# Full two-phase kernel: convolution branch, then gated message layer and graph layer, with hand-placed semaphores and split float32r matmuls

A Trainium2 kernel in raw Bass, reviewed for correctness before it was run.

## The reference

~~~python
import numpy as np
import jax
import jax.numpy as jnp
def _softmax(x, axis=-1):
    return jax.nn.softmax(x, axis=axis)
def _gelu(x):
    return jax.nn.gelu(x, approximate=True)
def _silu(x):
    return jax.nn.silu(x)
def _sigmoid(x):
    return jax.nn.sigmoid(x)
def _layernorm(x, axis=-1, eps=1e-5):
    m = jnp.mean(x, axis=axis, keepdims=True)
    v = jnp.var(x, axis=axis, keepdims=True)
    return (x - m) / jnp.sqrt(v + eps)
def _scatter_add(tgt, idx, src, axis=0):
    return tgt.at[idx].add(src)
def _segment_sum(src, seg, n):
    return jax.ops.segment_sum(src, seg, n)
kernel_name = 'mk_adj_resnorm_d2_adj_256_c4acf1'
def setup_inputs(seed: int = 0):
    np.random.seed(seed)
    _w = jnp.asarray
    def _rec_inputs():
        import jax
        import jax.numpy as jnp
        _gk = jax.random.key(seed)
        x = 7.22e-05 + 1 * jax.random.normal(jax.random.fold_in(_gk, 1), (128, 128, 256), jnp.float32)
        _a = jax.random.bernoulli(jax.random.fold_in(_gk, 2), 0.03125, (128, 128, 128))
        _a = jnp.logical_or(_a, jnp.swapaxes(_a, -1, -2))
        _a = jnp.logical_or(_a, jnp.eye(128, dtype=bool))
        _af = _a.astype(jnp.float32)
        adj = _af
        return x, adj
    x, adj = _rec_inputs()
    def _L0_gnn_setup():
        import jax, jax.numpy as jnp
        import numpy as np
        from jax import lax
        DIM = 256
        EPS = 1e-05
        def _bn(h, g, b, m, v):
            scale = g / jnp.sqrt(v + EPS)
            return h * scale[None, :, None] + (b - m * scale)[None, :, None]
        def _conv1d(h, w, pad):
            return lax.conv_general_dilated(h, w, window_strides=(1,), padding=[(pad, pad)], dimension_numbers=('NCH', 'OIH', 'NCH'))
        key = jax.random.key(seed)
        ks = jax.random.split(key, 16)
        bs, n, d = (16, 2048, DIM)
        s = 0.05
        return {'x': jax.random.normal(ks[0], (bs, n, d), jnp.float32), 'mask': jnp.ones((bs, n, n), jnp.float32), 'w_se': jax.random.normal(ks[1], (3, d), jnp.float32) * s, 'b_se': jnp.zeros((3,), jnp.float32), 'conv1_w': jax.random.normal(ks[2], (d, d, 1), jnp.float32) * s, 'bn1_g': jnp.ones((d,), jnp.float32), 'bn1_b': jnp.zeros((d,), jnp.float32), 'bn1_m': jnp.zeros((d,), jnp.float32), 'bn1_v': jnp.ones((d,), jnp.float32), 'conv2_w': jax.random.normal(ks[3], (d, d, 17), jnp.float32) * s, 'bn2_g': jnp.ones((d,), jnp.float32), 'bn2_b': jnp.zeros((d,), jnp.float32), 'bn2_m': jnp.zeros((d,), jnp.float32), 'bn2_v': jnp.ones((d,), jnp.float32), 'w_msg': jax.random.normal(ks[4], (d, d), jnp.float32) * s, 'b_msg': jnp.zeros((d,), jnp.float32), 'w_ih': jax.random.normal(ks[5], (3 * d, 2 * d), jnp.float32) * s, 'b_ih': jnp.zeros((3 * d,), jnp.float32), 'w_hh': jax.random.normal(ks[6], (3 * d, d), jnp.float32) * s, 'b_hh': jnp.zeros((3 * d,), jnp.float32)}
    _L0_gnn_all = _L0_gnn_setup()
    _L0_gnn_in = {k: v for k, v in _L0_gnn_all.items() if k in ('w_se', 'b_se', 'conv1_w', 'bn1_g', 'bn1_b', 'bn1_m', 'bn1_v', 'conv2_w', 'bn2_g', 'bn2_b', 'bn2_m', 'bn2_v', 'w_msg', 'b_msg', 'w_ih', 'b_ih', 'w_hh', 'b_hh', )}
    del _L0_gnn_all
    def _L1_gnn_setup():
        import jax, jax.numpy as jnp
        import numpy as np
        key = jax.random.key(seed)
        k1, k2, k3, k4 = jax.random.split(key, 4)
        B, N, F_in, F_out = (8, 2048, 256, 256)
        x = jax.random.normal(k1, (B, N, F_in), dtype=jnp.float32)
        adj = jax.random.uniform(k2, (B, N, N), dtype=jnp.float32)
        stdv = 1.0 / np.sqrt(F_out)
        weight = jax.random.uniform(k3, (F_in, F_out), dtype=jnp.float32, minval=-stdv, maxval=stdv)
        bias = jax.random.uniform(k4, (F_out,), dtype=jnp.float32, minval=-stdv, maxval=stdv)
        return {'x': x, 'adj': adj, 'weight': weight, 'bias': bias}
    _L1_gnn_all = _L1_gnn_setup()
    _L1_gnn_in = {k: v for k, v in _L1_gnn_all.items() if k in ('weight', 'bias', )}
    del _L1_gnn_all
    return {
        "x": x,
        "adj": adj,
        "L0_gnn_w_se": _L0_gnn_in["w_se"],
        "L0_gnn_b_se": _L0_gnn_in["b_se"],
        "L0_gnn_conv1_w": _L0_gnn_in["conv1_w"],
        "L0_gnn_bn1_g": _L0_gnn_in["bn1_g"],
        "L0_gnn_bn1_b": _L0_gnn_in["bn1_b"],
        "L0_gnn_bn1_m": _L0_gnn_in["bn1_m"],
        "L0_gnn_bn1_v": _L0_gnn_in["bn1_v"],
        "L0_gnn_conv2_w": _L0_gnn_in["conv2_w"],
        "L0_gnn_bn2_g": _L0_gnn_in["bn2_g"],
        "L0_gnn_bn2_b": _L0_gnn_in["bn2_b"],
        "L0_gnn_bn2_m": _L0_gnn_in["bn2_m"],
        "L0_gnn_bn2_v": _L0_gnn_in["bn2_v"],
        "L0_gnn_w_msg": _L0_gnn_in["w_msg"],
        "L0_gnn_b_msg": _L0_gnn_in["b_msg"],
        "L0_gnn_w_ih": _L0_gnn_in["w_ih"],
        "L0_gnn_b_ih": _L0_gnn_in["b_ih"],
        "L0_gnn_w_hh": _L0_gnn_in["w_hh"],
        "L0_gnn_b_hh": _L0_gnn_in["b_hh"],
        "L1_gnn_weight": _L1_gnn_in["weight"],
        "L1_gnn_bias": _L1_gnn_in["bias"],
    }
def reference(x, adj, L0_gnn_w_se, L0_gnn_b_se, L0_gnn_conv1_w, L0_gnn_bn1_g, L0_gnn_bn1_b, L0_gnn_bn1_m, L0_gnn_bn1_v, L0_gnn_conv2_w, L0_gnn_bn2_g, L0_gnn_bn2_b, L0_gnn_bn2_m, L0_gnn_bn2_v, L0_gnn_w_msg, L0_gnn_b_msg, L0_gnn_w_ih, L0_gnn_b_ih, L0_gnn_w_hh, L0_gnn_b_hh, L1_gnn_weight, L1_gnn_bias):
    import jax
    import jax.numpy as jnp
    def _L0_gnn_ref(x, mask, w_se, b_se, conv1_w, bn1_g, bn1_b, bn1_m, bn1_v, conv2_w, bn2_g, bn2_b, bn2_m, bn2_v, w_msg, b_msg, w_ih, b_ih, w_hh, b_hh):
        import jax, jax.numpy as jnp
        import numpy as np
        from jax import lax
        DIM = 256
        EPS = 1e-05
        def _bn(h, g, b, m, v):
            scale = g / jnp.sqrt(v + EPS)
            return h * scale[None, :, None] + (b - m * scale)[None, :, None]
        def _conv1d(h, w, pad):
            return lax.conv_general_dilated(h, w, window_strides=(1,), padding=[(pad, pad)], dimension_numbers=('NCH', 'OIH', 'NCH'))
        d = x.shape[-1]
        xc = jnp.transpose(x, (0, 2, 1))
        h = _bn(_conv1d(xc, conv1_w, 0), bn1_g, bn1_b, bn1_m, bn1_v)
        h = jax.nn.relu(h)
        h = _bn(_conv1d(h, conv2_w, 8), bn2_g, bn2_b, bn2_m, bn2_v)
        x_conv = jnp.transpose(jax.nn.relu(h + xc), (0, 2, 1))
        s = x @ w_se.T + b_se
        sq = jnp.sum(s * s, axis=-1)
        dist = sq[:, :, None] + sq[:, None, :] - 2.0 * jnp.einsum('bnd,bmd->bnm', s, s)
        A = jnp.exp(-dist) * mask
        msg = jax.nn.relu(x @ w_msg.T + b_msg)
        x_nmp = jnp.einsum('bnm,bmd->bnd', A, msg)
        x_in = jnp.concatenate([x_conv, x_nmp], axis=-1)
        gi = x_in @ w_ih.T + b_ih
        gh = x @ w_hh.T + b_hh
        gi_r, gi_z, gi_n = (gi[..., :d], gi[..., d:2 * d], gi[..., 2 * d:])
        gh_r, gh_z, gh_n = (gh[..., :d], gh[..., d:2 * d], gh[..., 2 * d:])
        r = jax.nn.sigmoid(gi_r + gh_r)
        z = jax.nn.sigmoid(gi_z + gh_z)
        nn_ = jnp.tanh(gi_n + r * gh_n)
        return (1.0 - z) * nn_ + z * x
    def _L1_gnn_ref(x, adj, weight, bias):
        import jax, jax.numpy as jnp
        import numpy as np
        support = jnp.einsum('bni,io->bno', x, weight)
        out = jnp.einsum('bnm,bmo->bno', adj, support)
        return out + bias
    x = _layernorm(x + _L0_gnn_ref(x, adj, L0_gnn_w_se, L0_gnn_b_se, L0_gnn_conv1_w, L0_gnn_bn1_g, L0_gnn_bn1_b, L0_gnn_bn1_m, L0_gnn_bn1_v, L0_gnn_conv2_w, L0_gnn_bn2_g, L0_gnn_bn2_b, L0_gnn_bn2_m, L0_gnn_bn2_v, L0_gnn_w_msg, L0_gnn_b_msg, L0_gnn_w_ih, L0_gnn_b_ih, L0_gnn_w_hh, L0_gnn_b_hh), axis=-1)
    x = _layernorm(x + _L1_gnn_ref(x, adj, L1_gnn_weight, L1_gnn_bias), axis=-1)
    return x
_drawn_inputs = setup_inputs
def setup_inputs(seed=0):
    import zlib
    import numpy as np
    out = dict(_drawn_inputs(seed))
    spreads = {'L0_gnn_b_se': (0.0, 0.8),
     'L0_gnn_bn1_g': (1.0, 0.2),
     'L0_gnn_bn1_b': (0.0, 0.1),
     'L0_gnn_bn1_m': (0.0, 0.1),
     'L0_gnn_bn1_v': (1.0, 0.537),
     'L0_gnn_bn2_g': (1.0, 0.2),
     'L0_gnn_bn2_b': (0.0, 0.428),
     'L0_gnn_bn2_m': (0.0, 0.316),
     'L0_gnn_bn2_v': (1.0, 0.2),
     'L0_gnn_b_msg': (0.0, 0.1),
     'L0_gnn_b_ih': (0.0, 0.1),
     'L0_gnn_b_hh': (0.0, 0.275)}
    factors = {'L1_gnn_bias': 3.423}
    for name, (base, spread) in spreads.items():
        noise = np.random.default_rng([zlib.crc32(name.encode()), seed]).standard_normal(out[name].shape)
        drawn = base * np.exp(spread * noise) if base else spread * noise
        out[name] = jnp.asarray(drawn.astype(out[name].dtype))
    for name, factor in factors.items():
        out[name] = (out[name] * factor).astype(out[name].dtype)
    return out
~~~

## The kernel

A first version; none has passed the check yet.

The kernel computes both residual layers for 32 groups of four graphs. A first block runs the two convolutions with folded batch norms and stores `x_conv` to DRAM. A second block software-pipelines the distance attention, the GRU gates, both layer norms and the adjacency product over neighbouring groups. Large products run in float32r as three matmuls over rounded high and low parts, to keep nearly fp32 accuracy. Every engine runs its own loop, ordered by counted semaphores.

~~~python
from contextlib import ExitStack
import concourse.bass as bass
from concourse import mybir
F32 = mybir.dt.float32
F32R = mybir.dt.float32r
ALU = mybir.AluOpType
ACT = mybir.ActivationFunctionType
P = 128
KT = 2
D = KT * P
GB = 4
COLS = GB * P
GROUPS = 32
TAPS = 17
PAD = TAPS // 2
PADDED = P + 2 * PAD
EPS = 1e-5
SE = 3
SE_ROWS = 2 * 32 + SE
def wait(engine, semaphore, count):
    if not isinstance(count, int) or count > 0:
        engine.wait_ge(semaphore, count)
def rounded_parts(engine, chain, high, low, value):
    sem, n = chain
    engine.tensor_copy(high, value).then_inc(sem, 1)
    engine.wait_ge(sem, n + 1)
    engine.tensor_tensor(low, value, high.bitcast(F32), ALU.subtract).then_inc(sem, 1)
    return sem, n + 2
def conv_branch(nc, xT, conv1_wT, conv2_wT, bn, x_conv):
    with ExitStack() as ctx:
        def sb(name, shape, dt=F32):
            return ctx.enter_context(nc.sbuf_tensor(name, shape, dt))
        def sem(name):
            return ctx.enter_context(nc.semaphore(name))
        w1 = [sb(f"conv1_{part}", [P, KT, D], F32R) for part in ("high", "low")]
        w2 = [sb(f"conv2_{part}", [P, KT, TAPS, D], F32R) for part in ("high", "low")]
        w1_raw = sb("conv1_raw", [P, KT, D])
        w2_raw = sb("conv2_raw", [P, 2, TAPS * D])
        bn_raw = sb("bn_raw", [P, 8, KT])
        bn_tmp = sb("bn_tmp", [P, 4, KT])
        minus_half = sb("minus_half", [P, 2 * KT])
        scale = sb("bn_scale", [P, 2, KT])
        shift = sb("bn_shift", [P, 2, KT])
        x = [sb(f"cx_{i}", [P, KT, COLS]) for i in range(2)]
        xh = [sb(f"cxh_{i}", [P, KT, COLS], F32R) for i in range(2)]
        xl = [sb(f"cxl_{i}", [P, KT, COLS], F32R) for i in range(2)]
        h = [sb(f"h_{i}", [P, KT, GB, P]) for i in range(2)]
        hh = [sb(f"hh_{i}", [P, KT, GB, PADDED], F32R) for i in range(2)]
        hl = [sb(f"hl_{i}", [P, KT, GB, PADDED], F32R) for i in range(2)]
        z = [sb(f"z_{i}", [P, KT, COLS]) for i in range(2)]
        y = [sb(f"y_{i}", [P, KT, COLS]) for i in range(2)]
        p1 = ctx.enter_context(nc.psum_tensor("p1", [P, KT, COLS], F32))
        p2 = [ctx.enter_context(nc.psum_tensor(f"p2_{i}", [P, KT, COLS], F32)) for i in range(2)]
        s_small = sem("small_loaded")
        s_w2 = sem("conv2_loaded")
        s_w = sem("conv_parts")
        s_bn = sem("bn_chain")
        s_zero = sem("pads_zeroed")
        s_x = [sem(f"cx_loaded_{i}") for i in range(2)]
        s_xh = sem("cx_high")
        s_xl = sem("cx_low")
        s_c1 = sem("conv1_done")
        s_h = sem("h_ready")
        s_hh = sem("hh_ready")
        s_hl = sem("hl_ready")
        s_c2 = sem("conv2_done")
        s_z = sem("z_ready")
        s_y = sem("y_ready")
        s_st = [sem(f"x_conv_stored_{i}") for i in range(2)]
        block = ctx.enter_context(nc.Block())
        @block.sync
        def _(sp):
            sp.dma_start(w1_raw[:], conv1_wT).then_inc(s_small, 16)
            sp.dma_start(bn_raw[:], bn).then_inc(s_small, 16)
            def load(g, i, count):
                sp.dma_start(x[i][:], xT[g].rearrange("k p c -> p k c")).then_inc(s_x[i], 16)
            for g in range(2):
                load(g, g, 1)
            for k in range(KT):
                sp.dma_start(w2_raw[:, k, :], conv2_wT[k]).then_inc(s_w2, 16)
            with sp.Fori(0, GROUPS // 2 - 1) as t:
                for i in range(2):
                    sp.wait_ge(s_z, KT * (2 * t + i + 1))
                    load(2 * t + i + 2, i, None)
        @block.gpsimd
        def _(pool):
            last = None
            for i in range(2):
                for part in (hh[i], hl[i]):
                    for edge in (part[:, :, :, 0:PAD], part[:, :, :, PADDED - PAD:PADDED]):
                        pool.memset(edge.bitcast(F32), 0.0).then_inc(s_zero, 1)
            pool.memset(minus_half[:], -0.5).then_inc(s_bn, 1)
            pool.wait_ge(s_small, 32)
            v = bn_raw[:, 6:8, :]
            pool.tensor_scalar(bn_tmp[:, 0:2, :], v, EPS, None, ALU.add).then_inc(s_bn, 1)
            pool.wait_ge(s_bn, 2)
            pool.tensor_tensor(bn_tmp[:, 2:4, :], bn_tmp[:, 0:2, :],
                               minus_half[:].rearrange("p (a k) -> p a k", a=2), ALU.pow).then_inc(s_bn, 1)
            pool.wait_ge(s_bn, 3)
            pool.tensor_tensor(scale[:], bn_tmp[:, 2:4, :], bn_raw[:, 0:2, :], ALU.mult).then_inc(s_bn, 1)
            pool.wait_ge(s_bn, 4)
            pool.tensor_tensor(bn_tmp[:, 0:2, :], bn_raw[:, 4:6, :], scale[:], ALU.mult).then_inc(s_bn, 1)
            pool.wait_ge(s_bn, 5)
            pool.tensor_tensor(shift[:], bn_raw[:, 2:4, :], bn_tmp[:, 0:2, :], ALU.subtract).then_inc(s_bn, 1)
            def low_part(g, i):
                pool.wait_ge(s_xh, g + 1)
                if not (isinstance(g, int) and g < 2):
                    pool.wait_ge(s_c1, KT * (g - 1))
                pool.tensor_tensor(xl[i][:], x[i][:], xh[i][:].bitcast(F32), ALU.subtract).then_inc(s_xl, 1)
            for g in range(2):
                low_part(g, g)
            with pool.Fori(1, GROUPS // 2) as t:
                for i in range(2):
                    low_part(2 * t + i, i)
        @block.vector
        def _(dve):
            dve.wait_ge(s_small, 32)
            chain = rounded_parts(dve, (s_w, 0), w1[0][:], w1[1][:], w1_raw[:])
            for k in range(KT):
                dve.wait_ge(s_w2, 16 * KT if k == KT - 1 else 16 * KT)
                chain = rounded_parts(dve, chain, w2[0][:, k], w2[1][:, k],
                                      w2_raw[:, k, :].rearrange("p (t o) -> p t o", t=TAPS))
            def split_h(g, i):
                for k in range(KT):
                    dve.wait_ge(s_h, KT * g + k + 1)
                    if not (isinstance(g, int) and g < 2):
                        dve.wait_ge(s_c2, KT * (g - 1))
                    inner = slice(PAD, PAD + P)
                    dve.tensor_copy(hh[i][:, k, :, inner], h[i][:, k]).then_inc(s_hh, 1)
                    dve.wait_ge(s_hh, KT * g + k + 1)
                    dve.tensor_tensor(hl[i][:, k, :, inner], h[i][:, k],
                                      hh[i][:, k, :, inner].bitcast(F32), ALU.subtract).then_inc(s_hl, 1)
            def residual(g, i):
                for k in range(KT):
                    dve.wait_ge(s_c2, KT * g + k + 1)
                    if not (isinstance(g, int) and g < 2):
                        dve.wait_ge(s_y, KT * (g - 1))
                    dve.scalar_tensor_tensor(z[i][:, k, :], p2[i][:, k, :], scale[:, 1, k:k + 1],
                                             x[i][:, k, :], ALU.mult, ALU.add).then_inc(s_z, 1)
            dve.wait_ge(s_bn, 6)
            split_h(0, 0)
            for i in range(2):
                split_h(i + 1, 1 - i)
                residual(i, i)
            with dve.Fori(1, GROUPS // 2 - 1) as t:
                for i in range(2):
                    split_h(2 * t + i + 1, 1 - i)
                    residual(2 * t + i, i)
            split_h(GROUPS - 1, 1)
            residual(GROUPS - 2, 0)
            residual(GROUPS - 1, 1)
        @block.scalar
        def _(act):
            def bn1_relu(g, i):
                for k in range(KT):
                    act.wait_ge(s_c1, KT * g + k + 1)
                    if not (isinstance(g, int) and g < 2):
                        act.wait_ge(s_hl, KT * (g - 1))
                    act.activation(h[i][:, k].rearrange("p b n -> p (b n)"), p1[:, k, :], ACT.Relu,
                                   bias=shift[:, 0, k:k + 1], scale=scale[:, 0, k:k + 1]).then_inc(s_h, 1)
            def bn2_relu_at(t, i, first):
                g = 2 * t + i
                for k in range(KT):
                    act.wait_ge(s_z, KT * g + k + 1)
                    if not first:
                        act.wait_ge(s_st[i], 16 * t)
                    act.activation(y[i][:, k, :], z[i][:, k, :], ACT.Relu,
                                   bias=shift[:, 1, k:k + 1]).then_inc(s_y, 1)
                act.wait_ge(s_y, KT * (g + 1))
                act.dma_start(x_conv[g].rearrange("k p c -> p k c"), y[i][:]).then_inc(s_st[i], 16)
            def high_part(g, i, t):
                act.wait_ge(s_x[i], 16 * (t + 1))
                if not (isinstance(g, int) and g < 2):
                    act.wait_ge(s_c1, KT * (g - 1))
                act.activation(xh[i][:], x[i][:], ACT.Copy).then_inc(s_xh, 1)
            high_part(0, 0, 0)
            act.wait_ge(s_bn, 6)
            bn1_relu(0, 0)
            for i in range(2):
                high_part(i + 1, 1 - i, i)
                bn1_relu(i + 1, 1 - i)
                bn2_relu_at(0, i, True)
            with act.Fori(1, GROUPS // 2 - 1) as t:
                for i in range(2):
                    high_part(2 * t + i + 1, 1 - i, t + i)
                    bn1_relu(2 * t + i + 1, 1 - i)
                    bn2_relu_at(t, i, False)
            high_part(GROUPS - 1, 1, GROUPS // 2 - 1)
            bn1_relu(GROUPS - 1, 1)
            for i in range(2):
                bn2_relu_at(GROUPS // 2 - 1, i, False)
            for i in range(2):
                act.wait_ge(s_st[i], 16 * (GROUPS // 2))
        @block.tensor
        def _(pe):
            def conv1(g, i):
                pe.wait_ge(s_xl, g + 1)
                for o in range(KT):
                    if not (isinstance(g, int) and g < 1):
                        pe.wait_ge(s_h, KT * (g - 1) + o + 1)
                    n = 0
                    for wt, xt in ((w1[0], xh[i]), (w1[0], xl[i]), (w1[1], xh[i])):
                        for k in range(KT):
                            mm = nc.tensor.matmul(p1[:, o, :], wt[:, k, o * P:(o + 1) * P], xt[:, k, :],
                                                  start=n == 0, stop=n == 5)
                            n += 1
                    mm.then_inc(s_c1, 1)
            def conv2(g, i, o):
                if not (isinstance(g, int) and g < 2):
                    pe.wait_ge(s_z, KT * (g - 1))
                pe.wait_ge(s_hl, KT * (g + 1))
                n = 0
                for wt, ht in ((w2[0], hh[i]), (w2[0], hl[i]), (w2[1], hh[i])):
                    for k in range(KT):
                        for t in range(TAPS):
                            mm = nc.tensor.matmul(p2[i][:, o, :].rearrange("p (b n) -> p b n", b=GB),
                                                  wt[:, k, t, o * P:(o + 1) * P],
                                                  ht[:, k, :, t:t + P],
                                                  start=n == 0, stop=n == 6 * TAPS - 1)
                            n += 1
                mm.then_inc(s_c2, 1)
            def step(g, i, more=True):
                conv2(g, i, 0)
                if more:
                    conv1(g + 1, 1 - i)
                conv2(g, i, 1)
            pe.wait_ge(s_w, 2)
            conv1(0, 0)
            pe.wait_ge(s_zero, 8)
            pe.wait_ge(s_w, 2 + 2 * KT)
            for i in range(2):
                step(i, i)
            with pe.Fori(1, GROUPS // 2 - 1) as t:
                for i in range(2):
                    step(2 * t + i, i)
            step(GROUPS - 2, 0)
            step(GROUPS - 1, 1, more=False)
def gated_layer_and_graph_layer(nc, xT, adjT, x_conv, w_seT, w_msgT, w_ihT, w_hhT, w_l1, se_bias,
                                msg_bias, gate_bias, l1_bias, identity, out):
    with ExitStack() as ctx:
        def sb(name, shape, dt=F32):
            return ctx.enter_context(nc.sbuf_tensor(name, shape, dt))
        def sem(name):
            return ctx.enter_context(nc.semaphore(name))
        def bank(name):
            return ctx.enter_context(nc.psum_tensor(name, [P, COLS], F32))
        def pair(name, shape):
            return [sb(f"{name}_{part}", shape, F32R) for part in ("high", "low")]
        w_se = pair("w_se", [P, KT, SE_ROWS])
        w_msg = pair("w_msg", [P, KT, D])
        w_ih = pair("w_ih", [P, 2 * KT, 3 * D])
        w_hh = pair("w_hh", [P, KT, 3 * D])
        w_1 = pair("w_1", [P, KT, D])
        raw = sb("w_raw", [P, 2, 3 * D])
        ident = sb("ident", [P, P])
        bse = sb("se_bias_rows", [P, 1])
        bmsg_raw = sb("bmsg_raw", [P, D])
        bmsg = sb("bmsg", [2, D], F32R)
        bl1 = sb("bl1", [P, D])
        bg_raw = sb("bg_raw", [P, 8, KT])
        bg = sb("bg", [P, 4, KT])
        minus_half = sb("minus_half2", [P, GB])
        eps = sb("eps", [P, GB])
        carrier = sb("wait_carrier", [P, 1])
        x = [sb(f"x_{i}", [P, KT, COLS]) for i in range(2)]
        xp = [pair(f"x{i}", [P, KT, COLS]) for i in range(2)]
        xc = [sb(f"xc_{i}", [P, KT, COLS]) for i in range(2)]
        xcp = pair("xc", [P, KT, COLS])
        adj = sb("adj", [P, COLS])
        adj_o = sb("adj_o", [P, COLS])
        adjp = pair("adj", [P, COLS])
        se = sb("se", [P, COLS])
        left = sb("left", [P, COLS])
        right = sb("right", [P, COLS])
        ones = sb("ones", [P, COLS])
        e = sb("e", [P, COLS])
        a = sb("a", [P, COLS])
        ap = pair("a", [P, COLS])
        msg_sum = sb("msg_sum", [P, KT, COLS])
        msgp = pair("msg", [P, KT, COLS])
        nmpp = pair("nmp", [P, KT, COLS])
        r = sb("r", [P, KT, COLS])
        z = sb("zg", [P, KT, COLS])
        n_in = sb("n_in", [P, KT, COLS])
        n = sb("n", [P, KT, COLS])
        u = sb("u", [P, KT, COLS])
        stats = sb("stats", [P, 2, GB, 6])
        moments = sb("moments", [P, 2, GB, 2])
        rstd = sb("rstd", [P, 2, GB])
        x2 = sb("x2", [P, GB, D])
        x2b = [sb(f"x2b_{i}", [P, GB, D]) for i in range(2)]
        x2p = pair("x2", [P, KT, COLS])
        supp = pair("sup", [P, GB, D])
        y = sb("y2", [P, GB, D])
        res = sb("res", [P, GB, D])
        gate_banks = [bank(f"gate_{i}") for i in range(3)]
        work = [bank(f"work_{i}") for i in range(5)]
        s_load = sem("weights_loaded")
        s_vec = sem("vectors_loaded")
        s_wd = sem("weight_parts")
        s_init = sem("constants_ready")
        s_bg = sem("gate_bias_chain")
        s_x = [sem(f"x_loaded_{i}") for i in range(2)]
        s_xc = [sem(f"xc_loaded_{i}") for i in range(2)]
        s_adj = sem("adj_loaded")
        s_adjo = sem("adj_o_loaded")
        names = {}
        for name in ("x_high", "x_low", "xc_high", "xc_low", "se", "left", "right", "e", "a", "a_high",
                     "a_low", "adj_high", "adj_low", "msg_sum", "msg_high", "msg_low", "nmp_high", "nmp_low",
                     "r_tanh", "r_done", "z_tanh", "z_done", "rn", "n_in", "n_done", "diff", "zdiff", "nx",
                     "u_done", "stats", "moments", "var", "rstd", "x2", "x2b", "x2T_high", "x2T_low",
                     "sup_high", "sup_low", "y", "ystats", "ymoments", "yvar", "yrstd", "res",
                     "pe_se", "pe_msg", "pe_dist", "pe_nmp", "pe_r", "pe_hn", "pe_in", "pe_z",
                     "pe_uT", "pe_x2T", "pe_sup", "pe_out"):
            names[name] = sem("q_" + name)
        S = names
        s_out = sem("out_stored")
        block = ctx.enter_context(nc.Block())
        def steps(engine, step):
            def at(g, i):
                def has(k):
                    return 0 <= k < GROUPS
                step(g, i, g // 2, has(g), has(g + 1), has(g - 1), has(g - 2))
            for g in (-1, 0, 1):
                at(g, g % 2)
            with engine.Fori(1, GROUPS // 2 - 1) as t:
                for i in range(2):
                    step(2 * t + i, i, t, True, True, True, True)
            for g in range(GROUPS - 2, GROUPS + 2):
                at(g, g % 2)
        @block.sync
        def _(sp):
            weights = [(w_msgT, KT, D), (w_seT, KT, SE_ROWS), (w_l1, KT, D),
                       (w_ihT[0:KT * P], KT, 3 * D), (w_ihT[KT * P:], KT, 3 * D), (w_hhT, KT, 3 * D)]
            for dst, src in ((ident, identity), (bse, se_bias), (bmsg_raw, msg_bias), (bl1, l1_bias),
                             (bg_raw, gate_bias)):
                sp.dma_start(dst[:], src).then_inc(s_vec, 16)
            for j, (src, k, m) in enumerate(weights):
                if j:
                    sp.wait_ge(s_wd, 2 * j)
                sp.dma_start(raw[:, :, 0:m], src.rearrange("(k p) m -> p k m", p=P)).then_inc(s_load, 16)
            def step(g, i, t, now, ahead, behind, last):
                if ahead:
                    wait(sp, S["u_done"], KT * g)
                    sp.dma_start(x[1 - i][:], xT[g + 1].rearrange("k p c -> p k c")).then_inc(s_x[1 - i], 16)
                    wait(sp, S["xc_low"], g)
                    sp.dma_start(xc[1 - i][:], x_conv[g + 1].rearrange("k p c -> p k c")).then_inc(s_xc[1 - i], 16)
                    wait(sp, S["a"], g + 1)
                    sp.dma_start(adj[:], adjT[g + 1]).then_inc(s_adj, 16)
                if behind:
                    wait(sp, S["adj_low"], g - 1)
                    sp.dma_start(adj_o[:], adjT[g - 1]).then_inc(s_adjo, 16)
                if last:
                    sp.wait_ge(S["res"], GB * (g - 1))
                    sp.dma_start(out[bass.ts(g - 2, GB)].rearrange("b n d -> n b d"), res[:]).then_inc(s_out, 16)
            steps(sp, step)
            sp.wait_ge(s_out, 16 * GROUPS)
        @block.gpsimd
        def _(pool):
            pool.memset(ones[:], 1.0).then_inc(s_init, 1)
            pool.memset(left[:], 0.0).then_inc(s_init, 1)
            pool.memset(right[:], 0.0).then_inc(s_init, 1)
            pool.memset(minus_half[:], -0.5).then_inc(s_init, 1)
            pool.memset(eps[:], EPS).then_inc(s_init, 1)
            pool.wait_ge(s_init, 5)
            pool.memset(left[64:64 + SE, :], -1.0).then_inc(s_init, 1)
            pool.wait_ge(s_init, 6)
            pool.memset(right[32:32 + SE, :], 1.0).then_inc(s_init, 1)
            pool.wait_ge(s_vec, 16 * 5)
            pool.wait_ge(s_init, 7)
            pool.tensor_tensor(bg[:, 0:2, :], bg_raw[:, 0:2, :], bg_raw[:, 3:5, :], ALU.add).then_inc(s_bg, 1)
            pool.tensor_scalar(bg[:, 2, :], bg_raw[:, 2, :], 1.0, None, ALU.mult).then_inc(s_bg, 1)
            pool.tensor_scalar(bg[:, 3, :], bg_raw[:, 5, :], 1.0, None, ALU.mult).then_inc(s_bg, 1)
            pool.wait_ge(s_bg, 3)
            pool.tensor_scalar(bg[:, 0:2, :], bg[:, 0:2, :], 0.5, None, ALU.mult).then_inc(s_bg, 1)
            pool.wait_ge(s_bg, 4)
            def step(g, i, t, now, ahead, behind, last):
                if now:
                    pool.wait_ge(S["xc_high"], g + 1)
                    pool.tensor_tensor(xcp[1][:], xc[i][:], xcp[0][:].bitcast(F32), ALU.subtract).then_inc(S["xc_low"], 1)
                if behind:
                    pool.wait_ge(S["moments"], GB * g)
                    pool.tensor_tensor(rstd[:, 0, :], moments[:, 0, :, 1], eps[:], ALU.add).then_inc(S["var"], 1)
                    pool.wait_ge(S["var"], g)
                    pool.tensor_tensor(rstd[:, 0, :], rstd[:, 0, :], minus_half[:], ALU.pow).then_inc(S["rstd"], 1)
                if ahead:
                    pool.wait_ge(S["x_high"], g + 2)
                    wait(pool, S["pe_z"], KT * g)
                    pool.tensor_tensor(xp[1 - i][1][:], x[1 - i][:], xp[1 - i][0][:].bitcast(F32), ALU.subtract).then_inc(S["x_low"], 1)
                if last:
                    pool.wait_ge(S["ymoments"], GB * (g - 1))
                    pool.tensor_tensor(rstd[:, 1, :], moments[:, 1, :, 1], eps[:], ALU.add).then_inc(S["yvar"], 1)
                    pool.wait_ge(S["yvar"], g - 1)
                    pool.tensor_tensor(rstd[:, 1, :], rstd[:, 1, :], minus_half[:], ALU.pow).then_inc(S["yrstd"], 1)
                if behind:
                    pool.wait_ge(S["x2"], GB * g)
                    for b in range(GB):
                        pool.tensor_tensor(x2b[1 - i][:, b, :], x2[:, b, :], bl1[:], ALU.add).then_inc(S["x2b"], 1)
                if ahead:
                    pool.wait_ge(S["se"], g + 2)
                    wait(pool, S["pe_dist"], g + 1)
                    pool.tensor_tensor(left[0:SE, :], se[0:SE, :], se[0:SE, :], ALU.add).then_inc(S["left"], 1)
                    pool.tensor_scalar(right[0:SE, :], se[0:SE, :], 1.0, None, ALU.mult).then_inc(S["right"], 1)
                    pool.wait_ge(S["right"], 2 * (g + 1) + 1)
                    pool.tensor_tensor(right[64:64 + SE, :], se[64:64 + SE, :], se[64:64 + SE, :], ALU.mult).then_inc(S["right"], 1)
                    pool.wait_ge(S["right"], 2 * (g + 2))
                if behind:
                    pool.wait_ge(S["adj_high"], g)
                    pool.tensor_tensor(adjp[1][:], adj_o[:], adjp[0][:].bitcast(F32), ALU.subtract).then_inc(S["adj_low"], 1)
            steps(pool, step)
        @block.scalar
        def _(act):
            act.wait_ge(s_vec, 16 * 5)
            act.wait_ge(s_bg, 4)
            def step(g, i, t, now, ahead, behind, last):
                def gate_tanh(k):
                    act.wait_ge(S["pe_r"], KT * g + k + 1)
                    if k == 0:
                        wait(act, S["rn"], KT * g)
                    act.activation(r[:, k, :], gate_banks[k][:], ACT.Tanh, bias=bg[:, 0, k:k + 1], scale=0.5).then_inc(S["r_tanh"], 1)
                def candidate(k):
                    act.wait_ge(S["n_in"], KT * g + k + 1)
                    if k == 0:
                        wait(act, S["nx"], KT * g)
                    act.activation(n[:, k, :], n_in[:, k, :], ACT.Tanh, bias=bg[:, 2, k:k + 1]).then_inc(S["n_done"], 1)
                def z_tanh(k):
                    act.wait_ge(S["pe_z"], KT * g + k + 1)
                    if k == 0:
                        wait(act, S["zdiff"], KT * g)
                    act.activation(z[:, k, :], gate_banks[0 if k == 0 else 2][:], ACT.Tanh, bias=bg[:, 1, k:k + 1], scale=0.5).then_inc(S["z_tanh"], 1)
                if now:
                    act.wait_ge(s_xc[i], 16 * (t + 1))
                    wait(act, S["pe_z"], KT * g)
                    act.activation(xcp[0][:], xc[i][:], ACT.Copy).then_inc(S["xc_high"], 1)
                    gate_tanh(0)
                if ahead:
                    act.wait_ge(s_x[1 - i], 16 * (t + 1 + i))
                    wait(act, S["pe_z"], KT * g)
                    act.activation(xp[1 - i][0][:], x[1 - i][:], ACT.Copy).then_inc(S["x_high"], 1)
                if now:
                    candidate(0)
                    z_tanh(0)
                if behind:
                    for k in range(KT):
                        act.wait_ge(S["pe_x2T"], g)
                        act.activation(x2p[0][:, k, :], work[3 + k][:], ACT.Copy).then_inc(S["x2T_high"], 1)
                if ahead:
                    act.wait_ge(S["pe_se"], g + 2)
                    wait(act, S["left"], 2 * (g + 1))
                    wait(act, S["right"], 2 * (g + 1))
                    act.activation(se[0:SE_ROWS, :], work[2][0:SE_ROWS, :], ACT.Identity, bias=bse[0:SE_ROWS, :]).then_inc(S["se"], 1)
                    for h in range(2):
                        act.wait_ge(S["msg_sum"], KT * (g + 1) + h + 1)
                        act.activation(msgp[0][:, h, :], msg_sum[:, h, :], ACT.Relu).then_inc(S["msg_high"], 1)
                if now:
                    gate_tanh(1)
                if ahead:
                    act.wait_ge(S["pe_dist"], g + 2)
                    act.activation(e[:], work[2][:], ACT.Exp).then_inc(S["e"], 1)
                if behind:
                    act.wait_ge(s_adjo, 16 * g)
                    wait(act, S["pe_out"], g - 1)
                    act.activation(adjp[0][:], adj_o[:], ACT.Copy).then_inc(S["adj_high"], 1)
                    for h in range(2):
                        act.wait_ge(S["pe_sup"], g)
                        act.activation(supp[0][:, 2 * h:2 * h + 2, :].rearrange("p b d -> p (b d)"), work[3 + h][:], ACT.Copy).then_inc(S["sup_high"], 1)
                if now:
                    candidate(1)
                    z_tanh(1)
                if ahead:
                    for k in range(KT):
                        act.wait_ge(S["pe_nmp"], g + 2)
                        act.activation(nmpp[0][:, k, :], work[3 + k][:], ACT.Copy).then_inc(S["nmp_high"], 1)
            steps(act, step)
        @block.vector
        def _(dve):
            dve.wait_ge(s_vec, 16 * 5)
            chain = (s_wd, 0)
            targets = [([p[:] for p in w_msg], D), ([p[:] for p in w_se], SE_ROWS), ([p[:] for p in w_1], D),
                       ([p[:, 0:KT] for p in w_ih], 3 * D), ([p[:, KT:] for p in w_ih], 3 * D), ([p[:] for p in w_hh], 3 * D)]
            for j, (parts, m) in enumerate(targets):
                dve.wait_ge(s_load, 16 * (j + 1))
                chain = rounded_parts(dve, chain, parts[0], parts[1], raw[:, :, 0:m])
            def step(g, i, t, now, ahead, behind, last):
                gate_hn = (1, 2)
                gate_in = (2, 0)
                def reset_and_sum(k):
                    dve.wait_ge(S["r_tanh"], KT * g + k + 1)
                    dve.tensor_scalar(r[:, k, :], r[:, k, :], 0.5, 0.5, ALU.mult, ALU.add).then_inc(S["r_done"], 1)
                    dve.wait_ge(S["r_done"], KT * g + k + 1)
                    dve.wait_ge(S["pe_hn"], KT * g + k + 1)
                    if k == 0:
                        wait(dve, S["n_done"], KT * g)
                    dve.scalar_tensor_tensor(r[:, k, :], gate_banks[gate_hn[k]][:], bg[:, 3, k:k + 1], r[:, k, :], ALU.add, ALU.mult).then_inc(S["rn"], 1)
                    dve.wait_ge(S["rn"], KT * g + k + 1)
                    dve.wait_ge(S["pe_in"], KT * g + k + 1)
                    dve.tensor_tensor(n_in[:, k, :], gate_banks[gate_in[k]][:], r[:, k, :], ALU.add).then_inc(S["n_in"], 1)
                def blend(k, group, i):
                    dve.wait_ge(S["n_done"], KT * group + k + 1)
                    if k == 0:
                        wait(dve, S["pe_uT"], group)
                    dve.tensor_tensor(u[:, k, :], x[i][:, k, :], n[:, k, :], ALU.subtract).then_inc(S["diff"], 1)
                    dve.tensor_tensor(n[:, k, :], x[i][:, k, :], n[:, k, :], ALU.add).then_inc(S["nx"], 1)
                    dve.wait_ge(S["z_tanh"], KT * group + k + 1)
                    dve.tensor_scalar(z[:, k, :], z[:, k, :], 0.5, 0.5, ALU.mult, ALU.add).then_inc(S["z_done"], 1)
                    dve.wait_ge(S["z_done"], KT * group + k + 1)
                    dve.wait_ge(S["diff"], KT * group + k + 1)
                    dve.tensor_tensor(u[:, k, :], z[:, k, :], u[:, k, :], ALU.mult).then_inc(S["zdiff"], 1)
                    dve.wait_ge(S["zdiff"], KT * group + k + 1)
                    dve.wait_ge(S["nx"], KT * group + k + 1)
                    dve.tensor_tensor(u[:, k, :], u[:, k, :], n[:, k, :], ALU.add).then_inc(S["u_done"], 1)
                def norm_stats(which, source, stats_sem, moments_sem, group):
                    for b in range(GB):
                        dve.bn_stats(stats[:, which, b, :], source(b)).then_inc(S[stats_sem], 1)
                    dve.wait_ge(S[stats_sem], GB * (group + 1))
                    dve.memset(carrier[:], 0.0)
                    for b in range(GB):
                        dve.bn_aggr(moments[:, which, b, :], stats[:, which, b, :]).then_inc(S[moments_sem], 1)
                if last:
                    dve.wait_ge(S["pe_out"], g - 1)
                    wait(dve, S["x2b"], GB * (g - 1))
                    wait(dve, S["res"], GB * (g - 2))
                    for h in range(2):
                        dve.tensor_tensor(y[:, 2 * h:2 * h + 2, :].rearrange("p b d -> p (b d)"), work[h][:],
                                          x2b[i][:, 2 * h:2 * h + 2, :].rearrange("p b d -> p (b d)"), ALU.add).then_inc(S["y"], 1)
                    dve.wait_ge(S["y"], 2 * (g - 1))
                    norm_stats(1, lambda b: y[:, b, :], "ystats", "ymoments", g - 2)
                if behind:
                    dve.wait_ge(S["pe_uT"], g)
                    norm_stats(0, lambda b: work[b // 2][:, (b % 2) * D:(b % 2 + 1) * D], "stats", "moments", g - 1)
                if now:
                    reset_and_sum(0)
                if behind:
                    dve.wait_ge(S["rstd"], g)
                    wait(dve, S["pe_x2T"], g - 1)
                    wait(dve, S["x2b"], GB * (g - 1))
                    for b in range(GB):
                        dve.tensor_scalar(x2[:, b, :], work[b // 2][:, (b % 2) * D:(b % 2 + 1) * D],
                                          moments[:, 0, b, 0:1], rstd[:, 0, b:b + 1], ALU.subtract, ALU.mult).then_inc(S["x2"], 1)
                if last:
                    dve.wait_ge(S["yrstd"], g - 1)
                    wait(dve, s_out, 16 * (g - 2))
                    for b in range(GB):
                        dve.tensor_scalar(res[:, b, :], y[:, b, :], moments[:, 1, b, 0:1], rstd[:, 1, b:b + 1],
                                          ALU.subtract, ALU.mult).then_inc(S["res"], 1)
                if now:
                    blend(0, g, i)
                if behind:
                    for k in range(KT):
                        dve.wait_ge(S["x2T_high"], KT * (g - 1) + k + 1)
                        dve.tensor_tensor(x2p[1][:, k, :], work[3 + k][:], x2p[0][:, k, :].bitcast(F32), ALU.subtract).then_inc(S["x2T_low"], 1)
                if ahead:
                    dve.wait_ge(S["pe_msg"], g + 2)
                    wait(dve, S["msg_low"], KT * (g + 1))
                    for h in range(2):
                        dve.tensor_tensor(msg_sum[:, h, :].rearrange("p (b d) -> p b d", b=2),
                                          work[h][:].rearrange("p (b d) -> p b d", b=2),
                                          bmsg_raw[:].unsqueeze(1).to_broadcast([P, 2, D]), ALU.add).then_inc(S["msg_sum"], 1)
                    dve.wait_ge(S["se"], g + 2)
                    wait(dve, S["pe_dist"], g + 1)
                    dve.scalar_tensor_tensor(left[32:32 + SE, :], se[32:32 + SE, :], -1.0, se[32:32 + SE, :], ALU.mult, ALU.mult).then_inc(S["left"], 1)
                    wait(dve, S["pe_nmp"], g + 1)
                    for h in range(2):
                        dve.wait_ge(S["msg_high"], KT * (g + 1) + h + 1)
                        dve.scalar_tensor_tensor(msgp[1][:, h, :], msg_sum[:, h, :], 0.0, msgp[0][:, h, :].bitcast(F32), ALU.max, ALU.subtract).then_inc(S["msg_low"], 1)
                if behind:
                    for h in range(2):
                        dve.wait_ge(S["sup_high"], KT * (g - 1) + h + 1)
                        dve.tensor_tensor(supp[1][:, 2 * h:2 * h + 2, :].rearrange("p b d -> p (b d)"), work[3 + h][:],
                                          supp[0][:, 2 * h:2 * h + 2, :].rearrange("p b d -> p (b d)").bitcast(F32), ALU.subtract).then_inc(S["sup_low"], 1)
                if ahead:
                    dve.wait_ge(S["e"], g + 2)
                    dve.wait_ge(s_adj, 16 * (g + 2))
                    dve.tensor_tensor(a[:], e[:], adj[:], ALU.mult).then_inc(S["a"], 1)
                    dve.wait_ge(S["a"], g + 2)
                    dve.tensor_copy(ap[0][:], a[:]).then_inc(S["a_high"], 1)
                    dve.wait_ge(S["a_high"], g + 2)
                    dve.tensor_tensor(ap[1][:], a[:], ap[0][:].bitcast(F32), ALU.subtract).then_inc(S["a_low"], 1)
                if now:
                    reset_and_sum(1)
                    blend(1, g, i)
                if ahead:
                    for k in range(KT):
                        dve.wait_ge(S["nmp_high"], KT * (g + 1) + k + 1)
                        dve.tensor_tensor(nmpp[1][:, k, :], work[3 + k][:], nmpp[0][:, k, :].bitcast(F32), ALU.subtract).then_inc(S["nmp_low"], 1)
            steps(dve, step)
        @block.tensor
        def _(pe):
            pe.wait_ge(s_wd, 12)
            pe.wait_ge(s_init, 7)
            pe.wait_ge(s_vec, 16 * 5)
            def products(out_, pairs):
                calls = [c for l, r_ in pairs for c in ((l[0], r_[0]), (l[0], r_[1]), (l[1], r_[0]))]
                for j, (l, r_) in enumerate(calls):
                    mm = nc.tensor.matmul(out_, l, r_, start=j == 0, stop=j == len(calls) - 1)
                return mm
            def step(g, i, t, now, ahead, behind, last):
                def weight(w, k, m):
                    return [p[:, k, m * P:(m + 1) * P] for p in w]
                def rows(pair_, k):
                    return [p[:, k, :] for p in pair_]
                def x_terms(m):
                    return [(weight(w_hh, k, m), rows(xp[i], k)) for k in range(KT)]
                def in_terms(m):
                    return ([(weight(w_ih, k, m), rows(xcp, k)) for k in range(KT)]
                            + [(weight(w_ih, KT + k, m), rows(nmpp, k)) for k in range(KT)])
                def gate_r(k):
                    if k == 0:
                        pe.wait_ge(S["xc_low"], g + 1)
                        pe.wait_ge(S["nmp_low"], KT * (g + 1))
                        wait(pe, S["n_in"], KT * g)
                    else:
                        pe.wait_ge(S["rn"], KT * g + 1)
                    products(gate_banks[k][:], x_terms(k) + in_terms(k)).then_inc(S["pe_r"], 1)
                def gate_n(k):
                    if k == 1:
                        pe.wait_ge(S["n_in"], KT * g + 1)
                    else:
                        wait(pe, S["r_tanh"], KT * g)
                    products(gate_banks[1 + k][:], x_terms(2 * KT + k)).then_inc(S["pe_hn"], 1)
                    if k == 1:
                        pe.wait_ge(S["z_tanh"], KT * g + 1)
                    else:
                        wait(pe, S["z_tanh"], KT * g)
                    products(gate_banks[2 * (1 - k)][:], in_terms(2 * KT + k)).then_inc(S["pe_in"], 1)
                def gate_z(k):
                    if k == 0:
                        pe.wait_ge(S["r_tanh"], KT * g + 1)
                    else:
                        pe.wait_ge(S["rn"], KT * g + 2)
                    products(gate_banks[0 if k == 0 else 2][:], x_terms(KT + k) + in_terms(KT + k)).then_inc(S["pe_z"], 1)
                if last:
                    pe.wait_ge(S["sup_low"], KT * (g - 1))
                    pe.wait_ge(S["adj_low"], g - 1)
                    wait(pe, S["msg_sum"], KT * (min(g + 1, GROUPS) if isinstance(g, int) else g + 1))
                    for b in range(GB):
                        cols = slice(b * P, (b + 1) * P)
                        mm = products(work[b // 2][:, (b % 2) * D:(b % 2 + 1) * D],
                                      [([p[:, cols] for p in adjp], [p[:, b, :] for p in supp])])
                    mm.then_inc(S["pe_out"], 1)
                if now:
                    gate_r(0)
                if behind:
                    pe.wait_ge(S["u_done"], KT * g)
                    if last:
                        pe.wait_ge(S["y"], 2 * (g - 1))
                    elif now:
                        pe.wait_ge(S["msg_sum"], KT * (g + 1))
                    for b in range(GB):
                        for k in range(KT):
                            at = (b % 2) * D + k * P
                            mm = nc.tensor.transpose(work[b // 2][:, at:at + P], u[:, k, b * P:(b + 1) * P], ident[:])
                    mm.then_inc(S["pe_uT"], 1)
                if now:
                    gate_n(0)
                    gate_z(0)
                if behind:
                    pe.wait_ge(S["x2"], GB * g)
                    if now:
                        pe.wait_ge(S["nmp_low"], KT * (g + 1))
                    for k in range(KT):
                        for b in range(GB):
                            mm = nc.tensor.transpose(work[3 + k][:, b * P:(b + 1) * P], x2[:, b, k * P:(k + 1) * P], ident[:])
                    mm.then_inc(S["pe_x2T"], 1)
                if ahead:
                    xn = xp[1 - i]
                    pe.wait_ge(S["x_low"], g + 2)
                    wait(pe, S["e"], g + 1)
                    products(work[2][0:SE_ROWS, :], [([p[:, k, :] for p in w_se], rows(xn, k)) for k in range(KT)]).then_inc(S["pe_se"], 1)
                    for b in range(GB):
                        mm = products(work[b // 2][:, (b % 2) * D:(b % 2 + 1) * D],
                                      [([p[:, k, b * P:(b + 1) * P] for p in xn], [p[:, k, :] for p in w_msg]) for k in range(KT)])
                    mm.then_inc(S["pe_msg"], 1)
                if now:
                    gate_r(1)
                if ahead:
                    pe.wait_ge(S["left"], 2 * (g + 2))
                    pe.wait_ge(S["right"], 2 * (g + 2))
                    for b in range(GB):
                        cols = slice(b * P, (b + 1) * P)
                        mm = nc.tensor.matmul(work[2][:, cols], left[0:SE_ROWS, cols], right[0:SE_ROWS, cols], start=True, stop=True)
                    mm.then_inc(S["pe_dist"], 1)
                if behind:
                    pe.wait_ge(S["x2T_low"], KT * g)
                    for b in range(GB):
                        mm = products(work[3 + b // 2][:, (b % 2) * D:(b % 2 + 1) * D],
                                      [([p[:, k, b * P:(b + 1) * P] for p in x2p], [p[:, k, :] for p in w_1]) for k in range(KT)])
                    mm.then_inc(S["pe_sup"], 1)
                if now:
                    gate_n(1)
                    gate_z(1)
                if ahead:
                    pe.wait_ge(S["a_low"], g + 2)
                    pe.wait_ge(S["msg_low"], KT * (g + 2))
                    if behind:
                        pe.wait_ge(S["sup_low"], KT * g)
                    for k in range(KT):
                        for b in range(GB):
                            cols = slice(b * P, (b + 1) * P)
                            d0 = (b % 2) * D + k * P
                            mm = products(work[3 + k][:, cols],
                                          [([p[:, b // 2, d0:d0 + P] for p in msgp], [p[:, cols] for p in ap])])
                    mm.then_inc(S["pe_nmp"], 1)
            steps(pe, step)
def _layouts(inputs):
    import numpy as np
    c = {k: np.asarray(v) for k, v in inputs.items()}
    x, adj = c["x"], c["adj"]
    cols = lambda v: v.reshape(-1, P).T
    norms = [cols(c["L0_gnn_" + name]) for name in ("bn1_g", "bn2_g", "bn1_b", "bn2_b", "bn1_m", "bn2_m", "bn1_v", "bn2_v")]
    gates = [cols(c["L0_gnn_" + name][j * D:(j + 1) * D]) for name in ("b_ih", "b_hh") for j in range(3)]
    gates += [np.zeros_like(gates[0])] * 2
    w_se, b_se = c["L0_gnn_w_se"], c["L0_gnn_b_se"]
    w_seT = np.zeros((D, SE_ROWS), w_se.dtype)
    se_bias = np.zeros((P, 1), b_se.dtype)
    for q in range(3):
        w_seT[:, 32 * q:32 * q + SE] = w_se.T
        se_bias[32 * q:32 * q + SE, 0] = b_se
    return {
        "xT": x.reshape(GROUPS, GB, P, KT, P).transpose(0, 3, 4, 1, 2).reshape(GROUPS, KT, P, COLS),
        "adjT": adj.reshape(GROUPS, GB, P, P).transpose(0, 3, 1, 2).reshape(GROUPS, P, COLS),
        "conv1_wT": c["L0_gnn_conv1_w"][:, :, 0].T.reshape(KT, P, D).transpose(1, 0, 2),
        "conv2_wT": c["L0_gnn_conv2_w"].transpose(1, 2, 0).reshape(KT, P, TAPS * D),
        "bn": np.stack(norms, axis=1),
        "w_seT": w_seT,
        "w_msgT": c["L0_gnn_w_msg"].T,
        "w_ihT": c["L0_gnn_w_ih"].T,
        "w_hhT": c["L0_gnn_w_hh"].T,
        "w_l1": c["L1_gnn_weight"],
        "se_bias": se_bias,
        "msg_bias": np.broadcast_to(c["L0_gnn_b_msg"], (P, D)),
        "gate_bias": np.stack(gates, axis=1),
        "l1_bias": np.broadcast_to(c["L1_gnn_bias"], (P, D)),
        "identity": np.eye(P, dtype=np.float32),
    }
def kernel(**inputs):
    import numpy as np
    import concourse.bacc as bacc
    from concourse.bass_utils import run_bass_kernel_spmd
    nc = bacc.Bacc("TRN2", target_bir_lowering=False, num_devices=1)
    arrays = {name: np.ascontiguousarray(a) for name, a in _layouts(inputs).items()}
    t = {name: nc.dram_tensor(name, a.shape, mybir.dt.from_np(a.dtype), kind="ExternalInput").ap()
         for name, a in arrays.items()}
    out = nc.dram_tensor("out", (GROUPS * GB, P, D), F32, kind="ExternalOutput").ap()
    x_conv = nc.dram_tensor("x_conv", (GROUPS, KT, P, COLS), F32, kind="Internal").ap()
    conv_branch(nc, t["xT"], t["conv1_wT"], t["conv2_wT"], t["bn"], x_conv)
    gated_layer_and_graph_layer(nc, t["xT"], t["adjT"], x_conv, t["w_seT"], t["w_msgT"], t["w_ihT"], t["w_hhT"],
                                t["w_l1"], t["se_bias"], t["msg_bias"], t["gate_bias"], t["l1_bias"],
                                t["identity"], out)
    r = run_bass_kernel_spmd(nc, [arrays], core_ids=[0])
    return r.results[0]["out"]
~~~

## The check

The check is the build for the chip, then a run in the instruction-level simulator with its race detector on. The run must end, and the outputs must be finite and agree with the reference within bounds. The ways it can end:

A. it passes
B. a data race: two accesses to the same memory (SBUF, PSUM or DRAM) that nothing orders, a PSUM bank conflict among them
C. a semaphore race: a wait that different increments can meet, or an increment or clear that is not ordered with a wait and can change what the wait sees
D. deadlock or hang: instructions wait on each other for ever, whether the build finds the cycle, the simulator stops, or the run times out
E. NaN or inf turns up in an output or on the way
F. wrong values: finite, but they differ from the reference by more than the check allows
G. a read of memory that was never written or still holds another tile's data, or an access out of bounds
H. the build refuses the kernel: no space, an operand or instruction that the hardware rules do not allow, or a check of the builder such as low-precision accumulation
I. the chip stops the program with an error

## The review, before the run

**Space.** The conv block needs about 178,320 B per partition and six PSUM banks. The second block needs about 199,640 B and all eight banks. The Trainium skill's SBUF page gives roughly 208 KiB usable, so both fit.

**Conv block.**
- `x[i]` is reloaded after `sp.wait_ge(s_z, KT * (2 * t + i + 1))`. That residual follows conv2, which follows conv1, `s_xl` and `s_xh`, so all three readers are done.
- `xh` and `xl` are rewritten after `s_c1 >= KT*(g-1)`, `h` after `s_hl`, and `hh`/`hl` after `s_c2`.
- `p1` is guarded by `s_h`, `p2` by `s_z`, `z` by `s_y`, and `y` by `s_st[i] >= 16*t`.
- Trips: `split_h` covers 0, 1–2, 3–30 and 31; `residual` covers 0–1, 2–29, 30 and 31. `high_part` for group 31 waits for 256, which is sixteen loads.
- The final `s_st` waits cover every `x_conv` store before the second block reads it.

**Gate banks.** The PE order is r0→0, hn0→1, in0→2, z0→0, r1→1, hn1→2, in1→0, z1→2. Each rewrite waits for its previous reader: `n_in`, `r_tanh`, `z_tanh`, `r_tanh`, `rn`, `n_in`, `z_tanh`, `rn`. All eight counts match.

**Work banks.**
- Banks 0/1 go out, uT, msg. The guards are `msg_sum >= KT*(g+1)`, `y >= 2*(g-1)` and `x2 >= GB*g`.
- Bank 2 alternates se and dist, through `e`, `left` and `right`.
- Banks 3/4 go x2T, sup, nmp, through `nmp_low`, `x2T_low` and `sup_low`. The low-part reader always follows the ACT reader of the same bank, so no two engines share a bank.
- Two groups in one bank run one after the other. By the skill's PSUM page, the second start clears bits and not data, so the finished half survives.

**SBUF reuse.**
- `gate_tanh` waits for `rn`, although the `n_in` op still reads `r`. `gate_r(0)` waits for `n_in >= KT*g` before `pe_r`, which closes it.
- `candidate` waits for `nx` and not `u_done`. DVE has already waited for `pe_uT >= g`, which follows `u_done`, before it issues the next `n_in`.
- `rstd`, `moments`, `x2`, `x2b`, `xp`, `xcp`, `supp` and `adjp` are covered directly or transitively.
- DVE writes `left[32:35]` without waiting for `s_init`, but `se` depends on PE, which waited for 7.

**Semaphores.** `left` is incremented by both Pool and DVE. Every wait asks for the full total, and neither engine can start the next group before `pe_dist`, so no subset meets it. DMA semaphores either have one transfer in flight or are awaited at the total (`s_vec` 80, `s_small` 32).

**Deadlock.** Steps -1, 0, 1, 2, a steady step and 31–33 were walked across all engines; no cycle appears. In the tail, `min(g + 1, GROUPS)` stops the msg wait at 64, and adj_o reaches 512.

**Values.** The distance rows give 2s·s − |s_n|² − |s_m|². The adjacency is stored with m on partitions, as both products need. The blend gives x + n + z(x − n). Sigmoid through tanh uses halved biases. Conv pads and the full `left`/`right` areas are written before they are read. Partial-partition accesses start at 0, 32 or 64, and the two SBUF inputs of each DVE op share a quadrant.

**Doubtful.**
- Least trust: `pool.memset(edge.bitcast(F32), 0.0)`. It writes plain fp32 into tensors that a float32r matmul reads, and a builder that demands a rounding producer could refuse it. Zero is exact, so only a rule could object. The 67-column float32r stationary operand of `w_se` carries a similar, smaller risk.
- In `blend`, `n = x + n` directly follows the `diff` read of `n` on DVE with no wait. It is a write after read on one FIFO engine, where the read comes first. The skill's VectorE page documents stale data for read-after-write, and those cases all have waits here.
- `carrier` is rewritten on one engine, and nobody reads it; each rewrite follows a wait for `stats` or `ystats` increments that DVE issued after the previous rewrite.
- The second block relies on the end of the first for a barrier, and it relies on semaphores that start from zero. No line here shows either.

Chances: A 0.53, B 0.12, C 0.05, D 0.05, E 0.02, F 0.05, G 0.03, H 0.14, I 0.01.

Forecast: A

## The result

The version passed the check.

## Why

The pass means that the build accepted the kernel, the race detector stayed silent, and the outputs met the bounds. No earlier try and no run with a line removed is shown, so the slips named below are reasoned from the code and not run.

**Convolution input.** Group g+2 reloads `x[i]` only after `sp.wait_ge(s_z, KT * (2 * t + i + 1))`. That count means both residual halves of group g are done, and they are the last readers. With the count lowered by `KT`, nothing else would hold SP back, and the load would race with the residual of group g, which still reads `x[i]`. The pair `s_x = [sem(f"cx_loaded_{i}") ...]` matters too. Loads 0 and 1 are in flight together, and on one shared semaphore a wait for 16 could be met by parts of both.

**x_conv.** The second block reads what ACT stored. `act.wait_ge(s_st[i], 16 * (GROUPS // 2))` waits for all 16 stores of each buffer. Without it, no printed line would order the last two stores against the later loads.

**Gate banks.** Three banks hold eight results per group. Each rewrite waits for the previous reader:
- r0 waits for `n_in >= KT*g`, and z0 for `r_tanh >= KT*g+1`.
- hn1 waits for `n_in >= KT*g+1`, and in1 for `z_tanh >= KT*g+1`.
- z1 waits for `rn >= KT*g+2`.
- hn0, in0 and r1 wait for `r_tanh >= KT*g`, `z_tanh >= KT*g` and `rn >= KT*g+1`.

**Work banks and the tail.** `out` goes into banks 0 and 1 after `msg_sum`. The total of `msg_sum` is 32 × 2 = 64. The expression `min(g + 1, GROUPS)` keeps the wait at 64 in steps 32 and 33. Without the cap, PE would wait in step 32 for 66, which never comes.

**Shared counter.** `left` is raised by Pool and DVE. PE waits for `2 * (g + 2)`, the full total. Neither engine can run ahead, because Pool and DVE both wait for `pe_dist` before writing `left`. A wait for an odd count could be met by either increment.

**Single buffers.** DVE rewrites `res` after `wait(dve, s_out, 16 * (g - 2))`, which means that every earlier store has landed. Without it, DVE could overwrite bytes still being stored. For `rstd[:, 0]`, Pool waited in the previous step for `pool.wait_ge(S["x2"], GB * g)`, so the old values had been used. For `rstd[:, 1]`, DVE waits for `res` before the next `y`.

**Biases.** DVE reads `bg[:, 3, ...]` but never waits for `s_bg`. It first waits for `r_tanh`, and ACT issues that only after `act.wait_ge(s_bg, 4)`.

**Numbers.** Each large product adds high×high, high×low and low×high, so of the four partial products low×low is dropped. The distance product uses plain fp32 `left` and `right`. Rows between the three strips are zero in both from the memsets, so they add nothing.

**Not settled.** The error margin is not shown. The barrier between the two blocks, and semaphores starting from zero in the second, are not visible in any line. The run also does not say which waits are needed: several appear to be implied by others through engine order.

## On a chip

No chip run is shown. The simulator pass leaves open whether float32r rounding on silicon keeps the same error, and whether `blend` is safe where DVE writes `n` right after the `diff` op reads it, with no wait between. This rests on the code alone; nothing shown measures that write-after-read.

## The review in hindsight

The forecast was right. The deciding step was listing the PE order of the three gate banks with the reader that frees each one, then doing the same for the five work banks. Together with the SBUF list, the trip counts and the tail cap `min(g + 1, GROUPS)`, it turned up no unordered access between engines and no unreachable count.

The place trusted least, `pool.memset(edge.bitcast(F32), 0.0)` into tensors that a float32r matmul reads, was accepted by the build. So was the 67-column stationary operand. The 0.14 for a refusal was a fair hedge, since no printed line could close it.

Two real gaps remain, neither of which changed the result. The review closed a list of buffers with "covered directly or transitively" and quoted no line, although `rstd` needs a chain from the previous step. It also never noted that DVE reads `bg` without a wait for `s_bg`. That is safe through waits on other engines' work, such as `r_tanh`, and it deserved the same treatment given to `left` and `s_init`.

## What to carry to other kernels

For a software pipeline with hand-placed semaphores, list each bank's contents in issue order and find the wait that names the last reader of the previous contents. Check the first and last steps separately: compare the largest count waited for with the total number of increments. Where an engine reads data without a direct wait, write out the chain through the other engines before calling it safe. Where a counter is raised by two engines, check that each wait asks for the full total and that neither engine can raise it for the next round before that wait is met.
